# A change to a kernel

A Trainium2 kernel in Tile for eight cores. Each change is traced through the code before it is run; then its result is given, and at the end why.

## The inputs

From the reference program:

~~~python
kernel_name = 'mk_seq_preln_d2_jaxref_r8_ad51bc'
~~~

The reference program's inputs, by name, type and shape, before any split over the cores:

~~~text
L0_attn_x: bfloat16 [2, 1024, 128]
L0_attn_ln_gamma: bfloat16 [128]
L0_attn_ln_beta: bfloat16 [128]
L0_attn_w_qkv: bfloat16 [128, 3072]
L0_attn_w_out: bfloat16 [1024, 128]
L0_ffn_switch_w: bfloat16 [128, 8]
L0_ffn_switch_b: bfloat16 [8]
L0_ffn_w1: bfloat16 [8, 128, 512]
L0_ffn_b1: bfloat16 [8, 512]
L0_ffn_w2: bfloat16 [8, 512, 128]
L0_ffn_b2: bfloat16 [8, 128]
L1_attn_Wq: bfloat16 [128, 128]
L1_attn_bq: bfloat16 [128]
L1_attn_Wk: bfloat16 [128, 128]
L1_attn_bk: bfloat16 [128]
L1_attn_Wv: bfloat16 [128, 128]
L1_attn_bv: bfloat16 [128]
L1_attn_Wo: bfloat16 [128, 128]
L1_attn_bo: bfloat16 [128]
L1_ffn_W_r: bfloat16 [128, 128]
L1_ffn_W_k: bfloat16 [128, 128]
L1_ffn_W_v: bfloat16 [128, 128]
L1_ffn_mu_r: bfloat16 [128]
L1_ffn_mu_k: bfloat16 [128]
~~~

## The kernel

This version passes the check below.

~~~python
import numpy as np
import ml_dtypes
from concourse import mybir, bass
from concourse.libnrt import get_dma_mask_from_physical, logical_to_physical_core_id
ACT = mybir.ActivationFunctionType
ALU = mybir.AluOpType
BF = mybir.dt.bfloat16
F32 = mybir.dt.float32
AX = mybir.AxisListType
POOL = mybir.EngineType.Pool
GROUPS = [list(range(8))]
HALVES = [[0, 1, 2, 3], [4, 5, 6, 7]]
EPS = 1e-5
def input_shard_spec():
    return {"L0_attn_x": ("core_a", None, None)}
def _bf(a):
    return np.ascontiguousarray(a, dtype=np.float32).astype(ml_dtypes.bfloat16)
def _rope_tables():
    inv = 1.0 / 10000.0 ** (np.arange(0, 64, 2, dtype=np.float32) / 64.0)
    pos = np.maximum(np.arange(1024, dtype=np.float32) - 1.0, 0.0)
    ang = inv[:, None] * pos[None, :]
    c, s = np.cos(ang), np.sin(ang)
    cos = np.concatenate([c, c, c, c], 0)
    sin = np.concatenate([-s, s, -s, s], 0)
    return _bf(np.stack([cos, sin], 1))
def _core_consts():
    t = np.zeros((4, 128, 260), np.float32)
    for j in range(4):
        for s in range(4):
            blk = (j + s) % 4
            t[j, :, 32 * s:32 * s + 32] = 1.0 if blk <= j else 0.0
            t[j, :, 128 + 32 * s:128 + 32 * s + 32] = 1.0 if blk <= j - 1 else 0.0
        t[j, :, 256] = 1.0 if j == 3 else 0.0
        t[j, :, 257] = 0.0 if j == 3 else 1.0
        t[j, :, 258] = 0.0 if j == 0 else 1.0
    return _bf(t)
def _consts():
    c = np.zeros((128, 128 + 4 + 128 + 264 + 128), np.float32)
    c[:, 0:128] = np.eye(128)
    for p in range(128):
        c[p, 128 + (p % 32) // 8] = 1.0
    for a in range(4):
        c[:, 132 + 32 * a + 8 * a:132 + 32 * a + 8 * a + 8] = 1.0
    c[:, 260:260 + 231] = 1.0
    c[:, 524:652] = 1.0
    return _bf(c)
def _masks4(src, dsts):
    legal = [get_dma_mask_from_physical(src, d) for d in dsts]
    used, out = 0, [0] * len(dsts)
    for k in sorted(range(len(dsts)), key=lambda i: bin(legal[i]).count("1")):
        free = [e for e in range(16) if (legal[k] & ~used) >> e & 1][:4]
        assert len(free) == 4
        for e in free:
            out[k] |= 1 << e
            used |= 1 << e
    return out
CHUNKS = [(0, 4), (4, 2), (6, 2)]
def kernel(tc, ins, outs):
    nc = tc.nc
    out = outs[0]
    V, S, G, T = nc.vector, nc.scalar, nc.gpsimd, nc.tensor
    x = ins["L0_attn_x"]
    NCH = len(CHUNKS)
    d_rope = nc.inline_tensor(_rope_tables(), name="c_rope")
    d_core = nc.inline_tensor(_core_consts(), name="c_core")
    d_cst = nc.inline_tensor(_consts(), name="c_cst")
    d_idf = nc.inline_tensor(np.eye(128, dtype=np.float32), name="c_idf")
    sb = tc.alloc_tile_pool(name="sb", bufs=1)
    wk = tc.alloc_tile_pool(name="wk", bufs=3)
    psS = tc.alloc_tile_pool(name="psS", bufs=2, space=bass.MemoryType.PSUM)
    psV = tc.alloc_tile_pool(name="psV", bufs=1, space=bass.MemoryType.PSUM)
    psM = tc.alloc_tile_pool(name="psM", bufs=2, space=bass.MemoryType.PSUM)
    def mk(shape, dt, name):
        return sb.tile(shape, dt, name=name)
    def misc(shape, dt=F32):
        return psM.tile(shape, dt, tag="m", name="m")
    S.preload_act_table_set("exp_and_others")
    xa = mk([128, 8, 128], BF, "xa")
    xv = x[0].rearrange("(m p) d -> p m d", p=128)
    nc.sync.dma_start(out=xa[:, 0:4, :], in_=xv[:, 0:4, :])
    nc.scalar.dma_start(out=xa[:, 4:8, :], in_=xv[:, 4:8, :])
    pid = nc.sync.partition_id()
    j = pid % 4
    W = mk([128, 3, 256], BF, "W")
    nc.sync.dma_start(
        out=W[:],
        in_=ins["L0_attn_w_qkv"].rearrange("d (s h c) -> h d s c", s=3, h=4)[bass.ds(j, 1)].squeeze(0),
    )
    cst = mk([128, 652], BF, "cst")
    nc.scalar.dma_start(out=cst[:], in_=d_cst[:, :])
    ident = cst[:, 0:128]
    amask = cst[:, 128:132]
    onesx = cst[:, 132:260]
    ones = cst[:, 524:652]
    gb = mk([128, 2], BF, "gb")
    nc.sync.dma_start(out=gb[:, 0:1], in_=ins["L0_attn_ln_gamma"].rearrange("(d o) -> d o", o=1))
    nc.sync.dma_start(out=gb[:, 1:2], in_=ins["L0_attn_ln_beta"].rearrange("(d o) -> d o", o=1))
    rope = mk([128, 2, 1024], BF, "rope")
    nc.scalar.dma_start(out=rope[:, :, 0:512], in_=d_rope[:, :, 0:512])
    nc.sync.dma_start(out=rope[:, :, 512:1024], in_=d_rope[:, :, 512:1024])
    xov = x[0].rearrange("(m j r) d -> j m r d", m=8, j=4)
    xo = []
    for c, (m0, nm) in enumerate(CHUNKS):
        t = mk([32 * nm, 128], BF, f"xo{c}")
        nc.sync.dma_start(out=t[:], in_=xov[bass.ds(j, 1), m0:m0 + nm].squeeze(0))
        xo.append(t)
    ccst = mk([128, 260], BF, "ccst")
    nc.sync.dma_start(out=ccst[:], in_=d_core[bass.ds(j, 1)].squeeze(0))
    idf = mk([128, 128], F32, "idf")
    nc.sync.dma_start(out=idf[:], in_=d_idf[:, :])
    WO = mk([128, 8, 128], BF, "WO")
    nc.sync.dma_start(out=WO[:], in_=ins["L0_attn_w_out"].rearrange("(k p) d -> p k d", p=128))
    sw = mk([128, 8], BF, "sw")
    nc.sync.dma_start(out=sw[:], in_=ins["L0_ffn_switch_w"][:, :])
    rows = mk([1, 8 + 128], BF, "rows")
    nc.sync.dma_start(out=rows[:, 0:8], in_=ins["L0_ffn_switch_b"].rearrange("(o d) -> o d", o=1))
    nc.sync.dma_start(out=rows[:, 8:136], in_=ins["L1_attn_bo"].rearrange("(o d) -> o d", o=1))
    W1 = mk([128, 8, 512], BF, "W1")
    nc.sync.dma_start(out=W1[:], in_=ins["L0_ffn_w1"].rearrange("e c f -> c e f"))
    B1 = mk([8, 512], BF, "B1")
    nc.sync.dma_start(out=B1[:], in_=ins["L0_ffn_b1"][:, :])
    B2 = mk([8, 128], BF, "B2")
    nc.sync.dma_start(out=B2[:], in_=ins["L0_ffn_b2"][:, :])
    W2 = mk([128, 8, 4, 128], BF, "W2")
    nc.sync.dma_start(
        out=W2[:].rearrange("p e k d -> p (e k) d"),
        in_=ins["L0_ffn_w2"].rearrange("e (k p) d -> p (e k) d", p=128),
    )
    wn = ["L1_attn_Wq", "L1_attn_Wk", "L1_attn_Wv", "L1_attn_Wo", "L1_ffn_W_r", "L1_ffn_W_k", "L1_ffn_W_v"]
    Wraw = mk([128, 7, 128], BF, "Wraw")
    for i, n in enumerate(wn):
        nc.sync.dma_start(out=Wraw[:, i, :], in_=ins[n][:, :])
    cols = mk([128, 5], BF, "cols")
    for i, n in enumerate(["L1_attn_bq", "L1_attn_bk", "L1_attn_bv", "L1_ffn_mu_r", "L1_ffn_mu_k"]):
        nc.sync.dma_start(out=cols[:, i:i + 1], in_=ins[n].rearrange("(d o) -> d o", o=1))
    mhalf = mk([128, 8], F32, "mhalf")
    G.memset(mhalf[:], -0.5)
    VT = mk([128, 8, 4, 65], BF, "VT")
    G.memset(VT[:, :, :, 64:65], 1.0)
    VX = mk([128, 8, 4, 128], BF, "VX")
    V.memset(VX[:], 0.0)
    Wsw = mk([128, 2, 4, 2, 32], BF, "Wsw")
    Wv5 = W[:, 0:2, :].rearrange("p s (h u c) -> p s h u c", h=4, u=2)
    for s in range(2):
        for u in range(2):
            G.tensor_copy(Wsw[:, s, :, u, :], Wv5[:, s, :, 1 - u, :])
    gbf = mk([128, 2], F32, "gbf")
    G.tensor_copy(gbf[:], gb[:])
    xnT = mk([128, 1024], BF, "xnT")
    st = mk([128, 8, 6], F32, "st")
    mv = mk([128, 8, 2], F32, "mv")
    rs = mk([128, 8], F32, "rs")
    vv = mk([128, 8], F32, "vv")
    def ln0(h):
        for m in range(4 * h, 4 * h + 4):
            V.bn_stats(st[:, m, :], xa[:, m, :])
        for m in range(4 * h, 4 * h + 4):
            V.bn_aggr(mv[:, m, :], st[:, m, :])
        V.tensor_scalar(vv[:, 4 * h:4 * h + 4], mv[:, 4 * h:4 * h + 4, 1], 1.0 + EPS, EPS * EPS, ALU.mult, ALU.add)
        G.tensor_tensor(rs[:, 4 * h:4 * h + 4], vv[:, 4 * h:4 * h + 4], mhalf[:, 0:4], ALU.pow)
        pt = misc([128, 4, 128], BF)
        for i in range(4):
            m = 4 * h + i
            xz = wk.tile([128, 128], BF, name="xz")
            e = V if i % 2 == 0 else G
            e.tensor_scalar(xz[:], xa[:, m, :], mv[:, m, 0:1], rs[:, m:m + 1], ALU.subtract, ALU.mult)
            T.transpose(pt[:, i, :], xz[:], ident)
        pf = pt[:].rearrange("p a b -> p (a b)")
        o = 512 * h
        V.tensor_scalar(xnT[:, o:o + 256], pf[:, 0:256], gbf[:, 0:1], gbf[:, 1:2], ALU.mult, ALU.add)
        S.activation(xnT[:, o + 256:o + 512], pf[:, 256:512], ACT.Identity, bias=gbf[:, 1:2], scale=gbf[:, 0:1])
    QT = [mk([128, 1024], BF, f"QT{p}") for p in range(2)]
    KT = [mk([128, 1024], BF, f"KT{p}") for p in range(2)]
    def qk_proj(s, p, h, dst, early=False):
        o = slice(512 * h, 512 * h + 512)
        wa = W[:, s, 128 * p:128 * p + 128]
        wb = Wsw[:, s, 2 * p:2 * p + 2, :, :].rearrange("p h u c -> p (h u c)")
        t1 = wk.tile([128, 2, 512], BF, name="t1")
        if early:
            a = psS.tile([128, 2, 512], F32, name="s")
            T.matmul(a[:, 0, :], wa, xnT[:, o], start=True, stop=True)
            T.matmul(a[:, 1, :], wb, xnT[:, o], start=True, stop=True)
            t0 = wk.tile([128, 2, 512], BF, name="t0")
            for i in range(2):
                S.copy(t0[:, i, :], a[:, i, :])
                V.tensor_mul(t1[:, i, :], t0[:, i, :], rope[:, i, o])
            V.tensor_add(dst[:, o], t1[:, 0, :], t1[:, 1, :])
        else:
            for i, w in enumerate((wa, wb)):
                a = misc([128, 512])
                T.matmul(a[:], w, xnT[:, o], start=True, stop=True)
                V.tensor_mul(t1[:, i, :], a[:], rope[:, i, o])
            G.tensor_add(dst[:, o], t1[:, 0, :], t1[:, 1, :])
    def v_proj(t2_, act=False):
        a = misc([128, 2, 256])
        for i in range(2):
            t = 2 * t2_ + i
            T.matmul(a[:, i, :], xnT[:, 128 * t:128 * t + 128], W[:, 2, :], start=True, stop=True)
        o = VT[:, 2 * t2_:2 * t2_ + 2, :, 0:64]
        i_ = a[:].rearrange("p t (h c) -> p t h c", h=4)
        if act:
            S.copy(o, i_)
        else:
            V.tensor_copy(o, i_)
    ln0(0)
    qk_proj(0, 0, 0, QT[0], early=True)
    qk_proj(1, 0, 0, KT[0], early=True)
    v_proj(0, act=True)
    ln0(1)
    v_proj(1)
    def rest_proj():
        qk_proj(1, 0, 1, KT[0])
        yield
        v_proj(2)
        yield
        v_proj(3)
        yield
        qk_proj(0, 1, 0, QT[1])
        yield
        qk_proj(1, 1, 0, KT[1])
        yield
        qk_proj(1, 1, 1, KT[1])
        yield
        qk_proj(0, 0, 1, QT[0])
        yield
        qk_proj(0, 1, 1, QT[1])
        yield
    WT = mk([128, 7, 128], BF, "WT")
    colf = mk([128, 5], F32, "colf")
    swf = mk([128, 8], F32, "swf")
    onef = mk([1, 128], F32, "onef")
    rowf = mk([1, 136], F32, "rowf")
    iota = mk([128, 8], F32, "iota")
    amf = mk([128, 4], F32, "amf")
    ccf = mk([128, 3], F32, "ccf")
    def consts():
        G.tensor_copy(ccf[:], ccst[:, 256:259])
        G.tensor_copy(amf[:], amask)
        G.tensor_copy(swf[:], sw[:])
        G.memset(onef[:], 1.0)
        G.tensor_copy(rowf[:], rows[:])
        for e in range(8):
            G.memset(iota[:, e:e + 1], float(e))
        yield
        for g0, g1 in ((0, 4), (4, 7)):
            pw = misc([128, 4, 128], BF)
            for i in range(g0, g1):
                T.transpose(pw[:, i - g0, :], Wraw[:, i, :], ident)
            V.tensor_copy(WT[:, g0:g1, :], pw[:, 0:g1 - g0, :])
            yield
        G.tensor_copy(colf[:], cols[:])
        yield
    def group_send(srcs, dst, dst_of):
        with tc.collective(replica_groups=GROUPS, shared_outs=[dst], sems=1, alternate_barrier_sems=True) as cc:
            (r,) = cc.sems
            for arm in tc.SwitchCoreId([POOL], n=128):
                me = arm.logical % 8
                base = arm.logical - me
                g0 = me - me % 4
                phys = [logical_to_physical_core_id(base + g0 + k, node_id_4=arm.node_id_4) for k in range(4)]
                masks = _masks4(arm.pa.phys, phys)
                cc.remote_dma_fused([
                    bass.RemoteDMATransfer(
                        srcs=[bass.Src(srcs(k))],
                        dsts=[bass.Dst(dst_of(me % 4, k), rid=arm.pa.rid, pnc=phys[k] % 8, write_sem=r.sem)],
                        dma_engine_mask=masks[k],
                    )
                    for k in range(4)
                ])
            cc.wait_inc(r, 16, acquire=[dst])
    def layer_norm(xt, n, o):
        s6 = wk.tile([128, 6], F32, name="s6")
        m2 = wk.tile([128, 2], F32, name="m2")
        r1 = wk.tile([128, 1], F32, name="r1")
        ve = wk.tile([128, 1], F32, name="ve")
        V.bn_stats(s6[0:n, :], xt)
        V.bn_aggr(m2[0:n, :], s6[0:n, :])
        V.tensor_scalar(ve[0:n, :], m2[0:n, 1:2], EPS, None, ALU.add)
        G.tensor_tensor(r1[0:n, :], ve[0:n, :], mhalf[0:n, 0:1], ALU.pow)
        V.tensor_scalar(o, xt, m2[0:n, 0:1], r1[0:n, 0:1], ALU.subtract, ALU.mult)
    RC = [[mk([128, 128 * nm], BF, f"R{c}{p}") for p in range(2)] for c, (m0, nm) in enumerate(CHUNKS)]
    def attn_block(c, p):
        m0, nm = CHUNKS[c]
        nq = 128 * nm
        per = 4 // nm
        pv = [psV.tile([128, 4, 65], F32, name=f"pv{a}") for a in range(2)]
        def scores(u):
            s = psS.tile([128, 2, 512], F32, name="s")
            for i in range(per):
                t = per * u + i
                for a in range(2):
                    T.matmul(
                        s[:, a, nq * i:nq * i + nq], KT[p][64 * a:64 * a + 64, 128 * t:128 * t + 128],
                        QT[p][64 * a:64 * a + 64, 128 * m0:128 * m0 + nq],
                        start=True, stop=True, tile_position=(64 * a, 0), skip_group_check=True,
                    )
            pt = wk.tile([128, 2, per, nq], BF, name="pt")
            S.activation(pt[:].rearrange("p a i q -> p a (i q)"), s[:, :, 0:per * nq], ACT.Exp, scale=0.125)
            return pt
        def values(u, pt):
            for i in range(per):
                t = per * u + i
                for a in range(2):
                    for m in range(nm):
                        T.matmul(
                            pv[a][:, m, :], pt[:, a, i, 128 * m:128 * m + 128], VT[:, t, 2 * p + a, :],
                            start=(t == 0 and m == 0), stop=(t == 7), skip_group_check=True,
                        )
        nu = 8 // per
        prev = scores(0)
        for u in range(nu):
            nxt = scores(u + 1) if u + 1 < nu else None
            yield
            values(u, prev)
            prev = nxt
            yield
        cx = wk.tile([128, 4, 2, 64], BF, name="cx")
        for a in range(2):
            rc = wk.tile([128, 4], F32, name="rc")
            V.reciprocal(rc[:, 0:nm], pv[a][:, 0:nm, 64])
            V.tensor_mul(
                cx[:, 0:nm, a, :], pv[a][:, 0:nm, 0:64], rc[:, 0:nm].unsqueeze(2).to_broadcast([128, nm, 64])
            )
        cf = cx[:].rearrange("p m a c -> p (m a c)")
        R = RC[c][p]
        group_send(lambda k: cf[32 * k:32 * k + 32, 0:128 * nm], R[:], lambda me, k: R[32 * me:32 * me + 32, :])
        yield
    x2 = [mk([32 * nm, 128], F32, f"x2{c}") for c, (m0, nm) in enumerate(CHUNKS)]
    pay = [mk([128, 34 * nm], BF, f"pay{c}") for c, (m0, nm) in enumerate(CHUNKS)]
    HT = [mk([128, 4, 34 * nm], BF, f"HT{c}") for c, (m0, nm) in enumerate(CHUNKS)]
    halo_src = mk([128, 2, 9], BF, "halo_src")
    V.memset(halo_src[:, :, 0:1], 0.0)
    def tail(c, idle):
        m0, nm = CHUNKS[c]
        n = 32 * nm
        def evac(o, i, alt):
            if idle and alt:
                S.copy(o, i)
            else:
                V.tensor_copy(o, i)
        po = misc([128, 128])
        k = 0
        for p in range(2):
            pt = misc([128, 4, 128], BF)
            for m in range(nm):
                T.transpose(pt[:, m, :], RC[c][p][:, 128 * m:128 * m + 128], ident)
            ct = wk.tile([128, 4, 4, 32], BF, name="ct")
            V.tensor_copy(
                ct[:, :, 0:nm, :].rearrange("p h m r -> p m h r"),
                pt[:, 0:nm, :].rearrange("p m (h r) -> p m h r", h=4),
            )
            for hg in range(4):
                T.matmul(
                    po[0:n, :], ct[:, hg, 0:nm, :].rearrange("p m r -> p (m r)"), WO[:, 2 * hg + p, :],
                    start=(k == 0), stop=(k == 7), skip_group_check=True,
                )
                k += 1
            yield
        x1 = wk.tile([128, 128], F32, name="x1")[0:n, :]
        V.tensor_add(x1, po[0:n, :], xo[c][:])
        tt = wk.tile([128, 128], F32, name="tt")[0:n, :]
        layer_norm(x1, n, tt)
        tb = wk.tile([128, 128], BF, name="tb")[0:n, :]
        G.tensor_copy(tb, tt)
        yield
        ptf = misc([128, 128])
        T.transpose(ptf[:, 0:n], tt, idf[0:n, 0:n])
        tTf = wk.tile([128, 128], F32, name="tTf")
        V.tensor_copy(tTf[:, 0:n], ptf[:, 0:n])
        pl = misc([128, 8])
        T.matmul(pl[0:n, :], tTf[:, 0:n], swf[:], start=True, stop=False)
        T.matmul(pl[0:n, :], onef[:, 0:n], rowf[:, 0:8], start=False, stop=True)
        lg = wk.tile([128, 8], F32, name="lg")[0:n, :]
        V.tensor_copy(lg, pl[0:n, :])
        mx = wk.tile([128, 8], F32, name="mx")[0:n, :]
        ix = wk.tile([128, 8], mybir.dt.uint32, name="ix")[0:n, :]
        V.max_with_indices(mx, ix, lg)
        ixf = wk.tile([128, 1], F32, name="ixf")[0:n, :]
        V.tensor_copy(ixf, ix[:, 0:1])
        mask = wk.tile([128, 8], BF, name="mask")[0:n, :]
        V.tensor_scalar(mask, iota[0:n, :], ixf, None, ALU.is_equal)
        yield
        dm = wk.tile([128, 8, 128], BF, name="dm")
        te = wk.tile([128, 8, 128], BF, name="te")
        for h in range(2):
            e0 = slice(4 * h, 4 * h + 4)
            V.tensor_mul(
                dm[0:n, e0, 0:n], ident[0:n, 0:n].unsqueeze(1).to_broadcast([n, 4, n]),
                mask[:, e0].unsqueeze(2).to_broadcast([n, 4, n]),
            )
            pe = misc([128, 4, 128])
            T.matmul(pe[:, :, 0:n], tb, dm[0:n, e0, 0:n], start=True, stop=True)
            evac(te[:, e0, 0:n], pe[:, :, 0:n], h == 0)
        nm_ = wk.tile([128, 1], F32, name="nm")[0:n, :]
        G.tensor_scalar(nm_, mx[:, 0:1], -1.0, None, ALU.mult)
        ex = wk.tile([128, 8], F32, name="ex")[0:n, :]
        den = wk.tile([128, 1], F32, name="den")[0:n, :]
        S.activation(ex, lg, ACT.Exp, bias=nm_, accum_out=den)
        gate = wk.tile([128, 1], F32, name="gate")[0:n, :]
        V.reciprocal(gate, den)
        gm = wk.tile([128, 8], F32, name="gm")[0:n, :]
        G.tensor_scalar(gm, mask, gate, 0.5, ALU.mult, ALU.mult)
        pm = misc([8, 128], BF)
        T.transpose(pm[:, 0:n], mask, ident[0:n, 0:n])
        mT = wk.tile([8, 128], BF, name="mT")[:, 0:n]
        V.tensor_copy(mT, pm[:, 0:n])
        yield
        pb = misc([128, 128])
        T.matmul(pb[0:n, :], mT, B2[:], start=True, stop=True)
        xc = x2[c][:]
        V.scalar_tensor_tensor(xc, pb[0:n, :], gate, x1, ALU.mult, ALU.add)
        gl = wk.tile([128, 4, 128], BF, name="gl")
        for h in range(2):
            ph = misc([128, 2, 128])
            for f2 in range(2):
                f = 2 * h + f2
                for e in range(8):
                    T.matmul(
                        ph[:, f2, 0:n], W1[:, e, 128 * f:128 * f + 128], te[:, e, 0:n], start=(e == 0), stop=False
                    )
                T.matmul(ph[:, f2, 0:n], B1[:, 128 * f:128 * f + 128], mT, start=False, stop=True)
                if f2 == 0:
                    yield
            xh = wk.tile([128, 2, 128], BF, name="xh")[:, :, 0:n]
            evac(xh, ph[:, :, 0:n], True)
            sq = wk.tile([128, 2, 128], BF, name="sq")[:, :, 0:n]
            V.tensor_mul(sq, xh, xh)
            V.tensor_scalar(sq, sq, 0.044715, 1.0, ALU.mult, ALU.add)
            V.tensor_mul(sq, sq, xh)
            th = wk.tile([128, 2, 128], BF, name="th")[:, :, 0:n]
            S.activation(th, sq, ACT.Tanh, scale=0.7978845608028654)
            V.scalar_tensor_tensor(gl[:, 2 * h:2 * h + 2, 0:n], th, 1.0, xh, ALU.add, ALU.mult)
            yield
        for h in range(2):
            py = misc([128, 4, 128])
            for f in range(4):
                T.matmul(
                    py[0:n].rearrange("p e d -> p (e d)"), gl[:, f, 0:n], W2[:, 4 * h:4 * h + 4, f, :],
                    start=(f == 0), stop=(f == 3),
                )
            for e in range(4):
                V.scalar_tensor_tensor(xc, py[0:n, e, :], gm[:, 4 * h + e:4 * h + e + 1], xc, ALU.mult, ALU.add)
            yield
        x2b = wk.tile([128, 128], BF, name="x2b")[0:n, :]
        G.tensor_copy(x2b, xc)
        h2 = wk.tile([128, 128], BF, name="h2")[0:n, :]
        layer_norm(xc, n, h2)
        pt = misc([128, 2, 128], BF)
        T.transpose(pt[:, 1, 0:n], x2b, ident[0:n, 0:n])
        T.transpose(pt[:, 0, 0:n], h2, ident[0:n, 0:n])
        pc = pay[c]
        hl = halo_src[:, :, m0 + 1:m0 + nm + 1]
        V.tensor_copy(hl, pt[:, :, 0:n].rearrange("p u (m r) -> p u m r", r=32)[:, :, :, 31])
        hs = wk.tile([128, 2, 4], F32, name="hs")[:, :, 0:nm]
        V.tensor_scalar(hs, halo_src[:, :, m0:m0 + nm], ccf[:, 0:1], None, ALU.mult)
        V.scalar_tensor_tensor(
            pc[:, n:n + 2 * nm].rearrange("p (u m) -> p u m", u=2), hl, ccf[:, 1:2], hs, ALU.mult, ALU.add
        )
        evac(pc[:, 0:n], pt[:, 0, 0:n], True)
        yield
        H = HT[c]
        group_send(lambda k: pc[:], H[:], lambda me, k: H[:, (me - k) % 4, :])
        yield
    Q4 = [mk([128, 4, 33 * nm], BF, f"Q4{c}") for c, (m0, nm) in enumerate(CHUNKS)]
    K1 = mk([128, 8, 128], BF, "K1")
    KA = mk([128, 8, 128], BF, "KA")
    KB = mk([128, 8, 128], BF, "KB")
    VM = mk([128, 8, 128], BF, "VM")
    VXv = VX[:].rearrange("p t a (g b d) -> p t a g b d", g=4, b=4)
    def prep(c, idle):
        m0, nm = CHUNKS[c]
        n = 32 * nm
        H = HT[c]
        ms = slice(m0, m0 + nm)
        pk = misc([128, 4, 128])
        T.matmul(pk[:, :, 0:n], WT[:, 1, :], H[:, :, 0:n], start=True, stop=True)
        ko = K1[:, ms, :].rearrange("p m (s r) -> p s m r", s=4)
        ki = pk[:, :, 0:n].rearrange("p s (m r) -> p s m r", r=32)
        if idle:
            S.activation(ko[:, 0:2], ki[:, 0:2], ACT.Identity, bias=colf[:, 1:2])
            V.tensor_scalar(ko[:, 2:4], ki[:, 2:4], colf[:, 1:2], None, ALU.add)
        else:
            V.tensor_scalar(ko, ki, colf[:, 1:2], None, ALU.add)
        yield
        pq = misc([128, 4, 33])
        T.matmul(pq[:, 0:nm, 1:33], WT[:, 0, :], H[:, 0, 0:n], start=True, stop=True, skip_group_check=True)
        T.matmul(pq[:, 0:nm, 0], WT[:, 0, :], H[:, 3, n:n + nm], start=True, stop=True, skip_group_check=True)
        for a in range(4):
            V.tensor_scalar(
                Q4[c][:, a, :], pq[:, 0:nm, :].rearrange("p m r -> p (m r)"), colf[:, 0:1], amf[:, a:a + 1],
                ALU.add, ALU.mult,
            )
        yield
        V.tensor_mul(KA[:, ms, :], K1[:, ms, :], ccst[:, 0:128].unsqueeze(1).to_broadcast([128, nm, 128]))
        (V if idle else G).tensor_mul(
            KB[:, ms, :], K1[:, ms, :], ccst[:, 128:256].unsqueeze(1).to_broadcast([128, nm, 128])
        )
        yield
        pvv = misc([128, 4, 128])
        for m in range(nm):
            for s in range(4):
                T.matmul(
                    pvv[32 * s:32 * s + 32, m, :], H[:, s, 32 * m:32 * m + 32], WT[:, 2, :],
                    start=True, stop=True, tile_position=(0, 32 * s), skip_group_check=True,
                )
        if idle:
            S.copy(VM[:, ms, :], pvv[:, 0:nm, :])
        else:
            V.tensor_copy(VM[:, ms, :], pvv[:, 0:nm, :])
        Vv = VM[:, ms, :].rearrange("p t (g a d) -> p t g a d", g=4, a=4)
        for a in range(4):
            (V if idle or a % 2 else G).tensor_copy(VXv[:, ms, a, :, a, :], Vv[:, :, :, a, :])
        yield
    nd = []
    started = set()
    def pv_mm(o, bank, quads, lhs, rhs, tp):
        st_ = any((bank, q) not in started for q in quads)
        started.update((bank, q) for q in quads)
        T.matmul(o, lhs, rhs, start=st_, stop=False, tile_position=tp, skip_group_check=True)
    def window(c):
        if not nd:
            nd.extend(psV.tile([128, 264], F32, name=f"pv{a}") for a in range(2))
        num, dnm = nd
        m0, nm = CHUNKS[c]
        items = [(t, m) for t in range(m0 + nm) for m in range(max(t, m0), m0 + nm)]
        chunks = [items[i:i + 3] for i in range(0, len(items), 3)]
        def runs_of(ch):
            runs, i = [], 0
            while i < len(ch):
                k = i
                while k + 1 < len(ch) and ch[k + 1][0] == ch[i][0]:
                    k += 1
                runs.append((ch[i][0], ch[i][1], k - i + 1, i))
                i = k + 1
            return runs
        def scores(ch, gp):
            s = psS.tile([128, 2, 512], F32, name="s")
            sv = s[:, :, 0:396].rearrange("p g (a c) -> p g a c", a=4)
            for t, m, k, off in runs_of(ch):
                parts = [(K1, 33 * (m - m0), 33 * off, 33 * k)]
                if m == t:
                    q0 = 33 * (m - m0)
                    parts = [(KA, q0 + 1, 33 * off + 1, 32), (KB, q0, 33 * off, 1)]
                    if k > 1:
                        parts.append((K1, q0 + 33, 33 * off + 33, 33 * (k - 1)))
                for lhs, q0, o0, w in parts:
                    for gi in range(2):
                        g = 2 * gp + gi
                        T.matmul(
                            sv[:, gi, :, o0:o0 + w], lhs[32 * g:32 * g + 32, t, :],
                            Q4[c][32 * g:32 * g + 32, :, q0:q0 + w],
                            start=True, stop=True, tile_position=(32 * g, 0), skip_group_check=True,
                        )
            w = 33 * len(ch)
            pt = wk.tile([128, 2, 4, 99], BF, name="pt1")
            S.activation(pt[:, :, :, 0:w], sv[:, :, :, 0:w], ACT.Exp, scale=float(8.0 ** -0.5))
            return pt
        def values(ch, gp, pt):
            for t, m, k, off in runs_of(ch):
                for a in range(4):
                    r = pt[:, :, a, 33 * off:33 * (off + k)]
                    for gi in range(2):
                        g = 2 * gp + gi
                        pv_mm(
                            num[32 * g:32 * g + 32, 33 * m:33 * (m + k)], 0, [g],
                            VX[:, t, a, 32 * g:32 * g + 32], r[:, gi, :], (0, 32 * g),
                        )
                    for gi in range(2):
                        g = (2 * gp + gi + 2) % 4
                        pv_mm(
                            dnm[32 * g:32 * g + 32, 33 * m:33 * (m + k)], 1, [g],
                            onesx[:, 32 * a:32 * a + 32], r[:, gi, :], (0, 32 * g),
                        )
        work = [(ch, gp) for ch in chunks for gp in range(2)]
        prev = scores(*work[0])
        for i, (ch, gp) in enumerate(work):
            nxt = scores(*work[i + 1]) if i + 1 < len(work) else None
            yield
            values(ch, gp, prev)
            prev = nxt
            yield
    def masked(c):
        num, dnm = nd
        m0, nm = CHUNKS[c]
        for t in range(m0 + 1, 8):
            hi = min(t, m0 + nm)
            o = slice(33 * m0, 33 * hi)
            rhs = cst[:, 260:260 + 33 * (hi - m0)]
            pv_mm(num[:, o], 0, range(4), VM[:, t, :], rhs, None)
            pv_mm(dnm[:, o], 1, range(4), ones, rhs, None)
        yield
    bob = rows[:, 8:136]
    qd = [nc.sync, nc.scalar]
    def finish(c):
        num, dnm = nd
        m0, nm = CHUNKS[c]
        n, w = 32 * nm, 33 * nm
        o = slice(33 * m0, 33 * m0 + w)
        rd = wk.tile([128, 132], F32, name="rd")[:, 0:w]
        V.reciprocal(rd[0:64], dnm[64:128, o])
        V.reciprocal(rd[64:128], dnm[0:64, o])
        V.tensor_mul(rd, num[:, o], rd)
        rv = rd.rearrange("p (m r) -> p m r", r=33)
        c8 = wk.tile([128, 4], BF, name="c8")[:, 0:nm]
        V.tensor_scalar(c8, rv[:, :, 0], colf[:, 2:3], None, ALU.add)
        cT = wk.tile([128, 128], BF, name="cT")[:, 0:n]
        V.tensor_scalar(cT.rearrange("p (m r) -> p m r", r=32), rv[:, :, 1:33], colf[:, 2:3], None, ALU.add)
        h3T = wk.tile([128, 4, 33], BF, name="h3T")[:, 0:nm, :]
        yield
        p8 = misc([4, 128])[0:nm, :]
        T.matmul(p8, c8, WT[:, 3, :], start=True, stop=False)
        T.matmul(p8, HT[c][:, 3, n + nm:n + 2 * nm], ident, start=False, stop=False)
        T.matmul(p8, ones[0:1, 0:nm], bob, start=False, stop=True)
        px = misc([128, 128])[0:n, :]
        T.matmul(px, cT, WT[:, 3, :], start=True, stop=False)
        T.matmul(px, ones[0:1, 0:n], bob, start=False, stop=True)
        x8 = wk.tile([4, 128], F32, name="x8")[0:nm, :]
        V.tensor_copy(x8, p8)
        x3 = wk.tile([128, 128], F32, name="x3")[0:n, :]
        V.tensor_add(x3, px, x2[c][:])
        h3 = wk.tile([128, 128], BF, name="h3")[0:n, :]
        layer_norm(x3, n, h3)
        h8 = wk.tile([4, 128], BF, name="h8")[0:nm, :]
        layer_norm(x8, nm, h8)
        yield
        pt = misc([128, 128], BF)[:, 0:n]
        T.transpose(pt, h3, ident[0:n, 0:n])
        V.tensor_copy(h3T[:, :, 1:33], pt.rearrange("p (m r) -> p m r", r=32))
        p8t = misc([128, 4], BF)[:, 0:nm]
        T.transpose(p8t, h8, ident[0:nm, 0:nm])
        if m0 == 0:
            V.tensor_scalar(h3T[:, 0:1, 0], p8t[:, 0:1], ccf[:, 2:3], None, ALU.mult)
            V.tensor_copy(h3T[:, 1:nm, 0], p8t[:, 1:nm])
        else:
            V.tensor_copy(h3T[:, :, 0], p8t)
        dx = wk.tile([128, 4, 32], BF, name="dx")[:, 0:nm, :]
        V.tensor_sub(dx, h3T[:, :, 1:33], h3T[:, :, 0:32])
        xr = wk.tile([128, 128], BF, name="xr")[:, 0:n]
        xk = wk.tile([128, 128], BF, name="xk")[:, 0:n]
        for dst, i in ((xk, 4), (xr, 3)):
            V.scalar_tensor_tensor(
                dst.rearrange("p (m r) -> p m r", r=32), dx, colf[:, i:i + 1], h3T[:, :, 0:32], ALU.mult, ALU.add
            )
        yield
        pk = misc([128, 128])[:, 0:n]
        T.matmul(pk, WT[:, 5, :], xk, start=True, stop=True)
        pr = misc([128, 128])[0:n, :]
        T.matmul(pr, xr, WT[:, 4, :], start=True, stop=True)
        rl = wk.tile([128, 128], F32, name="rl")[:, 0:n]
        V.tensor_scalar(rl, pk, 0.0, None, ALU.max)
        ka = wk.tile([128, 128], BF, name="ka")[:, 0:n]
        V.tensor_mul(ka, rl, rl)
        sg = wk.tile([128, 128], F32, name="sg")[0:n, :]
        S.activation(sg, pr, ACT.Tanh, scale=0.5)
        G.tensor_scalar(sg, sg, 0.5, 0.5, ALU.mult, ALU.add)
        yield
        pw = misc([128, 128])[0:n, :]
        T.matmul(pw, ka, WT[:, 6, :], start=True, stop=True)
        V.tensor_mul(sg, sg, pw)
        fin = mk([n, 128], BF, f"fin{c}")
        V.tensor_add(fin[:], sg, x3)
        yield
        allo = mk([n, 8, 128], BF, f"allo{c}")
        with tc.collective(replica_groups=GROUPS, shared_outs=[allo[:]], sems=1) as cc:
            (r,) = cc.sems
            inc = cc.remote_dma_broadcast_einops(allo[:], fin[:], remote_sem=r, repeat="R p f -> S p R f")
            cc.wait_inc(r, inc, acquire=[allo[:]])
        av = allo[:].rearrange("p (b j) d -> p b j d", b=2)
        ov = out.rearrange("b (m j r) d -> b m r j d", m=8, j=4)
        i = 0
        for m in range(nm):
            for b in range(2):
                qd[i % 2].dma_start(out=ov[b, m0 + m], in_=av[32 * m:32 * m + 32, b])
                i += 1
        yield
    def chain(*gs):
        for g in gs:
            yield from g
    def run(g):
        for _ in g:
            pass
    def weave(main, side, ratio=1):
        side_on = True
        for _ in main:
            for _ in range(ratio):
                if side_on and next(side, 1) == 1:
                    side_on = False
        return side
    def both(*gs):
        gs = list(gs)
        while gs:
            for g in list(gs):
                if next(g, 1) == 1:
                    gs.remove(g)
                else:
                    yield
    side = chain(rest_proj(), consts())
    weave(chain(attn_block(0, 0), attn_block(0, 1)), side)
    run(side)
    side = chain(tail(0, False), prep(0, False))
    a = attn_block(1, 0)
    for _ in range(4):
        next(a)
    weave(chain(a, attn_block(1, 1)), side)
    side = chain(side, tail(1, True), prep(1, True))
    weave(chain(attn_block(2, 0), attn_block(2, 1)), side)
    t2 = chain(tail(2, True), prep(2, True))
    weave(window(0), both(side, t2))
    run(side)
    weave(window(1), t2)
    run(t2)
    side = chain(masked(0), finish(0), masked(1), finish(1), masked(2))
    weave(window(2), side)
    run(side)
    run(finish(2))
    for pool in (psM, psV, psS, wk, sb):
        pool.release()
~~~

## The check

Each version is built for the chip and then run in the instruction-level simulator with its race detector on. The run must end, and the outputs must be finite and agree with the reference within bounds. A version can fail by a data race, a semaphore race, a deadlock, NaN or inf, wrong values, a read of memory that it has not written, or a refusal by the build. The simulator fills memory that was never written with NaN and refuses most reads of bytes that still belong to an earlier tile. Tile gives a tile its slot at its first write; tiles of one tag take their slots in the order in which the code first writes them, while other ready work may be reordered; a deadlock over slots is found when the kernel is built. The race detector takes semaphore waits and drains, with what follows from them, as order. Queue order serves between TensorE's matmuls and transposes, except in the row-tile case below; on another engine it does not order a compute instruction's write after an earlier compute instruction's read, whatever the distance. It also counts as data races, when nothing orders them, two engines on one PSUM bank and 32-partition quadrant, reads included; two matmuls from different row tiles of one tiling mode into one bank and quadrant; and two Pool instructions in which different Q7 cores both read or both write the same 16 partitions, the cores being counted from each operand's start partition. A wait on an engine's compute instruction covers its earlier compute instructions. Most reads of SBUF or PSUM bytes last written under another tensor's name are refused, padding included.

## Change 1, to the kernel above

~~~diff
--- before.py
+++ after.py
@@ -74,10 +74,14 @@
         return sb.tile(shape, dt, name=name)
     def misc(shape, dt=F32):
         return psM.tile(shape, dt, tag="m", name="m")
-    S.preload_act_table_set("exp_and_others")
+    sched = tc.manual_schedule(
+        engines={mybir.EngineType.PE, mybir.EngineType.Activation, mybir.EngineType.DVE}
+    )
+    sched.__enter__()
     xa = mk([128, 8, 128], BF, "xa")
     xv = x[0].rearrange("(m p) d -> p m d", p=128)
-    nc.sync.dma_start(out=xa[:, 0:4, :], in_=xv[:, 0:4, :])
+    nc.sync.dma_start(out=xa[:, 0:2, :], in_=xv[:, 0:2, :])
+    nc.scalar.dma_start(out=xa[:, 2:4, :], in_=xv[:, 2:4, :])
     nc.scalar.dma_start(out=xa[:, 4:8, :], in_=xv[:, 4:8, :])
     pid = nc.sync.partition_id()
     j = pid % 4
@@ -133,6 +137,7 @@
     cols = mk([128, 5], BF, "cols")
     for i, n in enumerate(["L1_attn_bq", "L1_attn_bk", "L1_attn_bv", "L1_ffn_mu_r", "L1_ffn_mu_k"]):
         nc.sync.dma_start(out=cols[:, i:i + 1], in_=ins[n].rearrange("(d o) -> d o", o=1))
+    S.preload_act_table_set("exp_and_others")
     mhalf = mk([128, 8], F32, "mhalf")
     G.memset(mhalf[:], -0.5)
     VT = mk([128, 8, 4, 65], BF, "VT")
@@ -145,52 +150,67 @@
         for u in range(2):
             G.tensor_copy(Wsw[:, s, :, u, :], Wv5[:, s, :, 1 - u, :])
     gbf = mk([128, 2], F32, "gbf")
-    G.tensor_copy(gbf[:], gb[:])
+    S.copy(gbf[:], gb[:])
     xnT = mk([128, 1024], BF, "xnT")
     st = mk([128, 8, 6], F32, "st")
     mv = mk([128, 8, 2], F32, "mv")
     rs = mk([128, 8], F32, "rs")
     vv = mk([128, 8], F32, "vv")
-    def ln0(h):
+    nb = mk([128, 8], F32, "nb")
+    def ln0_stats(h):
+        hs = slice(4 * h, 4 * h + 4)
         for m in range(4 * h, 4 * h + 4):
             V.bn_stats(st[:, m, :], xa[:, m, :])
         for m in range(4 * h, 4 * h + 4):
             V.bn_aggr(mv[:, m, :], st[:, m, :])
-        V.tensor_scalar(vv[:, 4 * h:4 * h + 4], mv[:, 4 * h:4 * h + 4, 1], 1.0 + EPS, EPS * EPS, ALU.mult, ALU.add)
-        G.tensor_tensor(rs[:, 4 * h:4 * h + 4], vv[:, 4 * h:4 * h + 4], mhalf[:, 0:4], ALU.pow)
-        pt = misc([128, 4, 128], BF)
+        V.tensor_scalar(vv[:, hs], mv[:, hs, 1], 1.0 + EPS, EPS * EPS, ALU.mult, ALU.add)
+        G.tensor_tensor(rs[:, hs], vv[:, hs], mhalf[:, 0:4], ALU.pow)
+    xzs = {}
+    def ln0_scale(h):
+        hs = slice(4 * h, 4 * h + 4)
+        V.scalar_tensor_tensor(nb[:, hs], mv[:, hs, 0], -1.0, rs[:, hs], ALU.mult, ALU.mult)
         for i in range(4):
             m = 4 * h + i
-            xz = wk.tile([128, 128], BF, name="xz")
-            e = V if i % 2 == 0 else G
-            e.tensor_scalar(xz[:], xa[:, m, :], mv[:, m, 0:1], rs[:, m:m + 1], ALU.subtract, ALU.mult)
-            T.transpose(pt[:, i, :], xz[:], ident)
+            xz = xzs[m] = mk([128, 128], BF, f"xz{m}")
+            if i < 2:
+                V.tensor_scalar(xz[:], xa[:, m, :], mv[:, m, 0:1], rs[:, m:m + 1], ALU.subtract, ALU.mult)
+            else:
+                S.activation(xz[:], xa[:, m, :], ACT.Identity, bias=nb[:, m:m + 1], scale=rs[:, m:m + 1])
+    def ln0_out(h):
+        pt = misc([128, 4, 128], BF)
+        for i in (0, 2, 1, 3):
+            T.transpose(pt[:, i, :], xzs[4 * h + i][:], ident)
         pf = pt[:].rearrange("p a b -> p (a b)")
         o = 512 * h
         V.tensor_scalar(xnT[:, o:o + 256], pf[:, 0:256], gbf[:, 0:1], gbf[:, 1:2], ALU.mult, ALU.add)
         S.activation(xnT[:, o + 256:o + 512], pf[:, 256:512], ACT.Identity, bias=gbf[:, 1:2], scale=gbf[:, 0:1])
     QT = [mk([128, 1024], BF, f"QT{p}") for p in range(2)]
     KT = [mk([128, 1024], BF, f"KT{p}") for p in range(2)]
-    def qk_proj(s, p, h, dst, early=False):
+    def qk_proj(s, p, h, dst, early=True):
         o = slice(512 * h, 512 * h + 512)
         wa = W[:, s, 128 * p:128 * p + 128]
         wb = Wsw[:, s, 2 * p:2 * p + 2, :, :].rearrange("p h u c -> p (h u c)")
         t1 = wk.tile([128, 2, 512], BF, name="t1")
-        if early:
-            a = psS.tile([128, 2, 512], F32, name="s")
-            T.matmul(a[:, 0, :], wa, xnT[:, o], start=True, stop=True)
-            T.matmul(a[:, 1, :], wb, xnT[:, o], start=True, stop=True)
-            t0 = wk.tile([128, 2, 512], BF, name="t0")
-            for i in range(2):
-                S.copy(t0[:, i, :], a[:, i, :])
-                V.tensor_mul(t1[:, i, :], t0[:, i, :], rope[:, i, o])
-            V.tensor_add(dst[:, o], t1[:, 0, :], t1[:, 1, :])
-        else:
-            for i, w in enumerate((wa, wb)):
-                a = misc([128, 512])
-                T.matmul(a[:], w, xnT[:, o], start=True, stop=True)
-                V.tensor_mul(t1[:, i, :], a[:], rope[:, i, o])
-            G.tensor_add(dst[:, o], t1[:, 0, :], t1[:, 1, :])
+        a = psS.tile([128, 2, 512], F32, name="s")
+        T.matmul(a[:, 0, :], wa, xnT[:, o], start=True, stop=True)
+        T.matmul(a[:, 1, :], wb, xnT[:, o], start=True, stop=True)
+        t0 = wk.tile([128, 2, 512], BF, name="t0")
+        for i in range(2):
+            S.copy(t0[:, i, :], a[:, i, :])
+            V.tensor_mul(t1[:, i, :], t0[:, i, :], rope[:, i, o])
+        V.tensor_add(dst[:, o], t1[:, 0, :], t1[:, 1, :])
+    def qk_late(s, p, h, dst):
+        o = slice(512 * h, 512 * h + 512)
+        wa = W[:, s, 128 * p:128 * p + 128]
+        wb = Wsw[:, s, 2 * p:2 * p + 2, :, :].rearrange("p h u c -> p (h u c)")
+        t1 = wk.tile([128, 2, 512], BF, name="t1")
+        for i, w in enumerate((wa, wb)):
+            a = misc([128, 512])
+            T.matmul(a[:], w, xnT[:, o], start=True, stop=True)
+            V.tensor_mul(t1[:, i, :], a[:], rope[:, i, o])
+            if i == 1:
+                (V if (s, p, h) == (1, 0, 1) else G).tensor_add(dst[:, o], t1[:, 0, :], t1[:, 1, :])
+            yield
     def v_proj(t2_, act=False):
         a = misc([128, 2, 256])
         for i in range(2):
@@ -202,29 +222,30 @@
             S.copy(o, i_)
         else:
             V.tensor_copy(o, i_)
-    ln0(0)
+    ln0_stats(0)
+    ln0_stats(1)
+    ln0_scale(0)
+    ln0_out(0)
     qk_proj(0, 0, 0, QT[0], early=True)
     qk_proj(1, 0, 0, KT[0], early=True)
     v_proj(0, act=True)
-    ln0(1)
-    v_proj(1)
     def rest_proj():
-        qk_proj(1, 0, 1, KT[0])
+        ln0_scale(1)
+        yield
+        ln0_out(1)
+        yield
+        yield from qk_late(1, 0, 1, KT[0])
+        v_proj(1)
         yield
         v_proj(2)
         yield
         v_proj(3)
         yield
-        qk_proj(0, 1, 0, QT[1])
-        yield
-        qk_proj(1, 1, 0, KT[1])
-        yield
-        qk_proj(1, 1, 1, KT[1])
-        yield
-        qk_proj(0, 0, 1, QT[0])
-        yield
-        qk_proj(0, 1, 1, QT[1])
-        yield
+        yield from qk_late(0, 1, 0, QT[1])
+        yield from qk_late(1, 1, 0, KT[1])
+        yield from qk_late(1, 1, 1, KT[1])
+        yield from qk_late(0, 0, 1, QT[0])
+        yield from qk_late(0, 1, 1, QT[1])
     WT = mk([128, 7, 128], BF, "WT")
     colf = mk([128, 5], F32, "colf")
     swf = mk([128, 8], F32, "swf")
@@ -234,11 +255,11 @@
     amf = mk([128, 4], F32, "amf")
     ccf = mk([128, 3], F32, "ccf")
     def consts():
-        G.tensor_copy(ccf[:], ccst[:, 256:259])
-        G.tensor_copy(amf[:], amask)
-        G.tensor_copy(swf[:], sw[:])
+        V.tensor_copy(ccf[:], ccst[:, 256:259])
+        V.tensor_copy(amf[:], amask)
+        V.tensor_copy(swf[:], sw[:])
         G.memset(onef[:], 1.0)
-        G.tensor_copy(rowf[:], rows[:])
+        V.tensor_copy(rowf[:], rows[:])
         for e in range(8):
             G.memset(iota[:, e:e + 1], float(e))
         yield
@@ -248,7 +269,7 @@
                 T.transpose(pw[:, i - g0, :], Wraw[:, i, :], ident)
             V.tensor_copy(WT[:, g0:g1, :], pw[:, 0:g1 - g0, :])
             yield
-        G.tensor_copy(colf[:], cols[:])
+        V.tensor_copy(colf[:], cols[:])
         yield
     def group_send(srcs, dst, dst_of):
         with tc.collective(replica_groups=GROUPS, shared_outs=[dst], sems=1, alternate_barrier_sems=True) as cc:
@@ -278,6 +299,20 @@
         V.tensor_scalar(ve[0:n, :], m2[0:n, 1:2], EPS, None, ALU.add)
         G.tensor_tensor(r1[0:n, :], ve[0:n, :], mhalf[0:n, 0:1], ALU.pow)
         V.tensor_scalar(o, xt, m2[0:n, 0:1], r1[0:n, 0:1], ALU.subtract, ALU.mult)
+    def ln_steps(xt, n, o, extra=None):
+        s6 = wk.tile([128, 6], F32, name="s6")
+        m2 = wk.tile([128, 2], F32, name="m2")
+        r1 = wk.tile([128, 1], F32, name="r1")
+        ve = wk.tile([128, 1], F32, name="ve")
+        V.bn_stats(s6[0:n, :], xt)
+        V.bn_aggr(m2[0:n, :], s6[0:n, :])
+        V.tensor_scalar(ve[0:n, :], m2[0:n, 1:2], EPS, None, ALU.add)
+        G.tensor_tensor(r1[0:n, :], ve[0:n, :], mhalf[0:n, 0:1], ALU.pow)
+        if extra:
+            extra()
+        yield
+        V.tensor_scalar(o, xt, m2[0:n, 0:1], r1[0:n, 0:1], ALU.subtract, ALU.mult)
+        yield
     RC = [[mk([128, 128 * nm], BF, f"R{c}{p}") for p in range(2)] for c, (m0, nm) in enumerate(CHUNKS)]
     def attn_block(c, p):
         m0, nm = CHUNKS[c]
@@ -338,8 +373,7 @@
                 S.copy(o, i)
             else:
                 V.tensor_copy(o, i)
-        po = misc([128, 128])
-        k = 0
+        cts = []
         for p in range(2):
             pt = misc([128, 4, 128], BF)
             for m in range(nm):
@@ -349,24 +383,27 @@
                 ct[:, :, 0:nm, :].rearrange("p h m r -> p m h r"),
                 pt[:, 0:nm, :].rearrange("p m (h r) -> p m h r", h=4),
             )
+            cts.append(ct)
+            yield
+        po = misc([128, 128])
+        for p in range(2):
             for hg in range(4):
                 T.matmul(
-                    po[0:n, :], ct[:, hg, 0:nm, :].rearrange("p m r -> p (m r)"), WO[:, 2 * hg + p, :],
-                    start=(k == 0), stop=(k == 7), skip_group_check=True,
+                    po[0:n, :], cts[p][:, hg, 0:nm, :].rearrange("p m r -> p (m r)"), WO[:, 2 * hg + p, :],
+                    start=(hg + p == 0), stop=(hg + p == 4), skip_group_check=True,
                 )
-                k += 1
-            yield
         x1 = wk.tile([128, 128], F32, name="x1")[0:n, :]
         V.tensor_add(x1, po[0:n, :], xo[c][:])
+        yield
         tt = wk.tile([128, 128], F32, name="tt")[0:n, :]
-        layer_norm(x1, n, tt)
+        yield from ln_steps(x1, n, tt)
         tb = wk.tile([128, 128], BF, name="tb")[0:n, :]
-        G.tensor_copy(tb, tt)
-        yield
+        V.tensor_copy(tb, tt)
         ptf = misc([128, 128])
         T.transpose(ptf[:, 0:n], tt, idf[0:n, 0:n])
         tTf = wk.tile([128, 128], F32, name="tTf")
         V.tensor_copy(tTf[:, 0:n], ptf[:, 0:n])
+        yield
         pl = misc([128, 8])
         T.matmul(pl[0:n, :], tTf[:, 0:n], swf[:], start=True, stop=False)
         T.matmul(pl[0:n, :], onef[:, 0:n], rowf[:, 0:8], start=False, stop=True)
@@ -388,28 +425,30 @@
                 dm[0:n, e0, 0:n], ident[0:n, 0:n].unsqueeze(1).to_broadcast([n, 4, n]),
                 mask[:, e0].unsqueeze(2).to_broadcast([n, 4, n]),
             )
+        nm_ = wk.tile([128, 1], F32, name="nm")[0:n, :]
+        V.tensor_scalar(nm_, mx[:, 0:1], -1.0, None, ALU.mult)
+        yield
+        pes = []
+        for h in range(2):
+            e0 = slice(4 * h, 4 * h + 4)
             pe = misc([128, 4, 128])
             T.matmul(pe[:, :, 0:n], tb, dm[0:n, e0, 0:n], start=True, stop=True)
             evac(te[:, e0, 0:n], pe[:, :, 0:n], h == 0)
-        nm_ = wk.tile([128, 1], F32, name="nm")[0:n, :]
-        G.tensor_scalar(nm_, mx[:, 0:1], -1.0, None, ALU.mult)
+            yield
         ex = wk.tile([128, 8], F32, name="ex")[0:n, :]
         den = wk.tile([128, 1], F32, name="den")[0:n, :]
         S.activation(ex, lg, ACT.Exp, bias=nm_, accum_out=den)
-        gate = wk.tile([128, 1], F32, name="gate")[0:n, :]
-        V.reciprocal(gate, den)
-        gm = wk.tile([128, 8], F32, name="gm")[0:n, :]
-        G.tensor_scalar(gm, mask, gate, 0.5, ALU.mult, ALU.mult)
         pm = misc([8, 128], BF)
         T.transpose(pm[:, 0:n], mask, ident[0:n, 0:n])
         mT = wk.tile([8, 128], BF, name="mT")[:, 0:n]
         V.tensor_copy(mT, pm[:, 0:n])
-        yield
-        pb = misc([128, 128])
-        T.matmul(pb[0:n, :], mT, B2[:], start=True, stop=True)
-        xc = x2[c][:]
-        V.scalar_tensor_tensor(xc, pb[0:n, :], gate, x1, ALU.mult, ALU.add)
+        gate = wk.tile([128, 1], F32, name="gate")[0:n, :]
+        V.reciprocal(gate, den)
+        gm = wk.tile([128, 8], F32, name="gm")[0:n, :]
+        V.tensor_scalar(gm, mask, gate, 0.5, ALU.mult, ALU.mult)
+        yield
         gl = wk.tile([128, 4, 128], BF, name="gl")
+        xhs, ths = [], []
         for h in range(2):
             ph = misc([128, 2, 128])
             for f2 in range(2):
@@ -427,10 +466,18 @@
             V.tensor_mul(sq, xh, xh)
             V.tensor_scalar(sq, sq, 0.044715, 1.0, ALU.mult, ALU.add)
             V.tensor_mul(sq, sq, xh)
+            yield
             th = wk.tile([128, 2, 128], BF, name="th")[:, :, 0:n]
             S.activation(th, sq, ACT.Tanh, scale=0.7978845608028654)
-            V.scalar_tensor_tensor(gl[:, 2 * h:2 * h + 2, 0:n], th, 1.0, xh, ALU.add, ALU.mult)
-            yield
+            xhs.append(xh)
+            ths.append(th)
+        pb = misc([128, 128])
+        T.matmul(pb[0:n, :], mT, B2[:], start=True, stop=True)
+        xc = x2[c][:]
+        V.scalar_tensor_tensor(xc, pb[0:n, :], gate, x1, ALU.mult, ALU.add)
+        for h in range(2):
+            V.scalar_tensor_tensor(gl[:, 2 * h:2 * h + 2, 0:n], ths[h], 1.0, xhs[h], ALU.add, ALU.mult)
+        yield
         for h in range(2):
             py = misc([128, 4, 128])
             for f in range(4):
@@ -442,13 +489,13 @@
                 V.scalar_tensor_tensor(xc, py[0:n, e, :], gm[:, 4 * h + e:4 * h + e + 1], xc, ALU.mult, ALU.add)
             yield
         x2b = wk.tile([128, 128], BF, name="x2b")[0:n, :]
-        G.tensor_copy(x2b, xc)
         h2 = wk.tile([128, 128], BF, name="h2")[0:n, :]
-        layer_norm(xc, n, h2)
+        yield from ln_steps(xc, n, h2, lambda: V.tensor_copy(x2b, xc))
         pt = misc([128, 2, 128], BF)
         T.transpose(pt[:, 1, 0:n], x2b, ident[0:n, 0:n])
         T.transpose(pt[:, 0, 0:n], h2, ident[0:n, 0:n])
         pc = pay[c]
+        evac(pc[:, 0:n], pt[:, 0, 0:n], True)
         hl = halo_src[:, :, m0 + 1:m0 + nm + 1]
         V.tensor_copy(hl, pt[:, :, 0:n].rearrange("p u (m r) -> p u m r", r=32)[:, :, :, 31])
         hs = wk.tile([128, 2, 4], F32, name="hs")[:, :, 0:nm]
@@ -456,8 +503,6 @@
         V.scalar_tensor_tensor(
             pc[:, n:n + 2 * nm].rearrange("p (u m) -> p u m", u=2), hl, ccf[:, 1:2], hs, ALU.mult, ALU.add
         )
-        evac(pc[:, 0:n], pt[:, 0, 0:n], True)
-        yield
         H = HT[c]
         group_send(lambda k: pc[:], H[:], lambda me, k: H[:, (me - k) % 4, :])
         yield
@@ -509,7 +554,7 @@
             V.tensor_copy(VM[:, ms, :], pvv[:, 0:nm, :])
         Vv = VM[:, ms, :].rearrange("p t (g a d) -> p t g a d", g=4, a=4)
         for a in range(4):
-            (V if idle or a % 2 else G).tensor_copy(VXv[:, ms, a, :, a, :], Vv[:, :, :, a, :])
+            V.tensor_copy(VXv[:, ms, a, :, a, :], Vv[:, :, :, a, :])
         yield
     nd = []
     started = set()
@@ -652,7 +697,7 @@
         V.tensor_mul(ka, rl, rl)
         sg = wk.tile([128, 128], F32, name="sg")[0:n, :]
         S.activation(sg, pr, ACT.Tanh, scale=0.5)
-        G.tensor_scalar(sg, sg, 0.5, 0.5, ALU.mult, ALU.add)
+        V.tensor_scalar(sg, sg, 0.5, 0.5, ALU.mult, ALU.add)
         yield
         pw = misc([128, 128])[0:n, :]
         T.matmul(pw, ka, WT[:, 6, :], start=True, stop=True)
@@ -670,7 +715,7 @@
         i = 0
         for m in range(nm):
             for b in range(2):
-                qd[i % 2].dma_start(out=ov[b, m0 + m], in_=av[32 * m:32 * m + 32, b])
+                (qd[i % 2] if c == NCH - 1 else nc.sync).dma_start(out=ov[b, m0 + m], in_=av[32 * m:32 * m + 32, b])
                 i += 1
         yield
     def chain(*gs):
@@ -694,24 +739,26 @@
                     gs.remove(g)
                 else:
                     yield
+    def skip(n):
+        for _ in range(n):
+            yield
     side = chain(rest_proj(), consts())
     weave(chain(attn_block(0, 0), attn_block(0, 1)), side)
     run(side)
-    side = chain(tail(0, False), prep(0, False))
-    a = attn_block(1, 0)
-    for _ in range(4):
-        next(a)
-    weave(chain(a, attn_block(1, 1)), side)
-    side = chain(side, tail(1, True), prep(1, True))
+    side = chain(skip(6), tail(0, False))
+    weave(chain(attn_block(1, 0), attn_block(1, 1)), side)
+    side = both(chain(side, prep(0, False)), chain(skip(6), tail(1, True)))
     weave(chain(attn_block(2, 0), attn_block(2, 1)), side)
-    t2 = chain(tail(2, True), prep(2, True))
-    weave(window(0), both(side, t2))
-    run(side)
+    t2 = chain(skip(4), tail(2, True), prep(2, True))
+    s1 = chain(side, prep(1, True))
+    weave(window(0), both(s1, t2))
+    run(s1)
     weave(window(1), t2)
     run(t2)
     side = chain(masked(0), finish(0), masked(1), finish(1), masked(2))
     weave(window(2), side)
     run(side)
     run(finish(2))
+    sched.__exit__(None, None, None)
     for pool in (psM, psV, psS, wk, sb):
         pool.release()
~~~

### Trace

1. Hunks in order.
 - `tc.manual_schedule` over PE, Activation and DVE; xa's first load split in two; the activation table preload moved.
 - gbf copied on ScalarE; ln0 split into `ln0_stats`, `ln0_scale`, `ln0_out`, with new tiles nb and xz0..xz7.
 - qk_proj reduced to its psS form; qk_late added, on tag "m" of psM; rest_proj reordered.
 - consts copies moved from Pool to VectorE; `ln_steps` added as a generator.
 - tail re-cut with more yields; lists cts, xhs, ths; gate, gm, pb and gl moved; evac of pay moved earlier.
 - prep's VX copies and finish's sg op moved to VectorE; output DMA queue choice changed.
 - The driver: `skip(n)`, new `both` and `chain` nesting, and the `weave` calls.

2. The load split: `xa[:, 0:2]`, `xa[:, 2:4]` and `xa[:, 4:8]` cover all eight blocks under one name. Each `bn_stats` reads one block, and Tile generates the waits. This closes.

3. New operands. `scalar_tensor_tensor(nb[:, hs], mv[:, hs, 0], -1.0, rs[:, hs], ...)` gives -mean*rstd in fp32 SBUF. Identity with scale rs and bias nb then gives (x-mean)*rstd, equal to the VectorE form. nb, rs and gbf are written before their readers in trace order. The moved Pool work touches SBUF only, and VectorE may do it. This closes.

4. Does attention block (0,0) find its projections? In `weave`, side call k follows main call k. The side calls are: 1 ln0_scale(1), 2 ln0_out(1), 3 and 4 qk_late for KT[0] half 1, 5 v_proj(1), 6 v_proj(2), 7 v_proj(3), 8 and 9 QT[1] half 0, 10 to 13 KT[1], 14 to 17 the QT second halves. `scores(4)` runs in main call 7, after side call 6, so KT[0] half 1 exists. `values(2)` runs in main call 6, after side call 5, so VT tiles 2 and 3 exist. `values(4)` runs in call 10 and block (0,1) starts in call 18, both late enough. The producers come first here, in one case by exactly one call.

5. tail's sums: `start=(hg + p == 0)` is true only at p=0, hg=0; `stop=(hg + p == 4)` is true only at p=1, hg=3. That is one group of eight matmuls in po. The moved gl and pb read xhs, ths, mT and gate, all produced earlier in the same tail. This closes.

6. Yields of the new tail: ct twice (1, 2); x1 (3); ln_steps (4, 5); tTf (6); mask (7); dm and nm_ (8); pe twice (9, 10); gm (11); h=0: after f2=0 (12), after sq (13); h=1: 14, 15; gl (16); py twice (17, 18); ln_steps (19, 20); after group_send (21). So tail takes 21 calls, and call 22 on `chain(tail, prep)` is the first to run any of prep.

7. Main yields of a chunk 1 or 2 attention block: nm=2, per = 4//2 = 2, nu = 8//2 = 4. The loop yields twice per u, so 8, plus one after group_send, so 9. Two blocks give 18 side calls.

8. First weave with `side = chain(skip(6), tail(0, False))`: 18 calls, 6 spent in skip, 12 in tail(0). It stops at yield 12, inside ph of h=0, with one "m" slot held.

9. Second weave with `side = both(chain(side, prep(0, False)), chain(skip(6), tail(1, True)))`. The body of both is `if next(g, 1) == 1: gs.remove(g)` and `else: yield`, inside the loop over g. One call on both therefore advances one generator, not both. The 18 calls split into 9 for X = chain(tail 0 rest, prep 0) and 9 for Y = chain(skip(6), tail 1). X covers tail(0) yields 13 (first call), 17 (fifth, middle) and 21 (ninth, last). Y spends 6 in skip and reaches tail(1) yield 3. Neither generator ends early, so no call is handed over. No `run(side)` follows this weave.

10. Slot question: could "m" block? While X holds ph across yields 12 to 13 and 14 to 15, Y is in skip, so the other slot is free. Two ct of tail(1) coexist with none of tail(0). No cycle arises up to this point.

11. State entering `weave(window(0), both(s1, t2))`: prep(0) has executed no line. Is anything of it needed at once? `for _ in main` calls next(window(0)) before any side call. That call appends nd, forms chunks and runs `prev = scores(*work[0])`. For m0=0 the items begin (0,0), (0,1), (0,2), so t=0, m=0, k=3, off=0. The parts are KA with columns 1..32, KB with column 0 and K1 with the remaining 66. The matmul takes `lhs[32 * g:32 * g + 32, t, :]` with `Q4[c][32 * g:32 * g + 32, :, q0:q0 + w]`.

12. Who writes those bytes? K1, KA, KB and Q4[0] are made by mk outside, without a memset. K1's only writes are `ko` in prep, KA's and KB's the tensor_mul lines of prep, and Q4's the four `V.tensor_scalar` lines of prep. `V.memset(VX[:], 0.0)` covers VX alone. Thus the first scores matmul reads KA[0:32, 0, :] and Q4[0][0:32, :, 1:33] before any write in trace order. Tile derives order from the traced accesses, so the later prep(0) can only be a write after this read; nothing brings it forward.

13. Does the next side call help? After the first main yield, both(s1, t2) advances s1 once, which starts prep(0) with K1 only. work[0] and work[1] have already been read by then, and KA comes two X calls later still. The gap is several steps, not one.

14. Remaining places, briefly. tail(2) could gain on tail(1) in this weave, because s1 is itself a both while t2 moves at full rate; this lies after the read of step 11. The changed output queue only reorders the issue of independent stores.

15. Weighing. The early arithmetic and the first weave hold up. The read of KA, KB, K1 and Q4[0] ahead of prep(0) does not depend on scheduling, since it is fixed by the Python trace order. The forecast is a read of tiles never written, at the first scores of window(0). The form could be a builder refusal, but the underlying fault is the unwritten read.

Verdict before the run: it reads memory that it has not written, or goes out of bounds (chance of passing: 5 in 100).

### Result

The version read memory that it had not written, or went out of bounds.

~~~text
concourse.bass_interp.WorkerFailure: Worker process crashed during simulation: 1 (exit code 1), 4 (exit code 1), 6 (exit code 1), 8 (exit code 1)
Worker 1 raised RuntimeError: Attempt to read data for sbuf tensor KA_279 (id: 76) accessed memory that's uninitialized
(The other workers' errors are in this exception's `raised`, and on stderr.)
~~~

## Trying a fix

Steps 9 to 12 found this fault: `KA_279` is `KA`, the tile whose `KA[0:32, 0, :]` the first scores of `window(0)` read while `prep(0, False)` is untraced. The repair exhausts that chain before the window; `window(1)` and `window(2)` already have `run(s1)` and `run(t2)`.

~~~diff
--- before.py
+++ after.py
@@ -748,6 +748,8 @@
     side = chain(skip(6), tail(0, False))
     weave(chain(attn_block(1, 0), attn_block(1, 1)), side)
-    side = both(chain(side, prep(0, False)), chain(skip(6), tail(1, True)))
+    s0 = chain(side, prep(0, False))
+    side = both(s0, chain(skip(6), tail(1, True)))
     weave(chain(attn_block(2, 0), attn_block(2, 1)), side)
+    run(s0)
     t2 = chain(skip(4), tail(2, True), prep(2, True))
     s1 = chain(side, prep(1, True))
~~~

`run(s0)` traces all four steps of prep(0) before `window(0)`; `both` then drops the spent generator. Tail(1), paused at yield 3, holds no "m" slot. In `window(0)` tail(1) reaches yield 11 and tail(2) yield 4, with at most two tiles of a wk tag live against three slots. `run(s1)` completes tail(1) and prep(1) before `window(1)`. What remains is a fault later in the kernel, which the first run never reached. Chance of passing: 85 in 100.

The patched version passed the check.

The run confirms that the order now holds on the traced program, with no later fault behind the first; nothing was run on a chip. It does not prove the slot counts of the forecast, only that no deadlock arose. The patch cures the fault. It gives up any weaving of `prep(0, False)` with attention or window steps. Cutting the `skip(6)` in front of tail(0) to at most `skip(2)`, which leaves the chain its 21 + 4 = 25 calls before `window(0)`, is another place to mend, untested.

## Why change 1 failed

Tile keeps conflicting accesses in traced order, so a write traced after a read cannot be brought before it. That rule is Tile's; the call counts come from the code.

The earlier kernel also had no drain before window(0). There its 13-yield tail and 4-yield prep(0) needed 17 of 14 + 18 = 32 side calls.

A chip would be harmed too (not run): TensorE would compute scores from bytes that prep(0) had not yet produced.

The trace in hindsight. The forecast was right, by the right cause. Step 9 decided it, with the counts of steps 6 to 8; steps 11 and 12 carried it to the read. Step 14's "full rate" is loose: by step 9, `both(s1, t2)` gives t2 only every other call. The message settles the doubt in step 15 whether "The form could be a builder refusal": the build succeeded and the simulator stopped at the read. Only worker 1's error is printed, so the same tile is not confirmed for workers 4, 6 and 8, though the same trace makes it likely. Step 14's worry about tail(2) gaining on tail(1) was left open by the failing run. In the patched version tail(1) enters `weave(window(0), ...)` at yield 3 and gets all of s1's calls, and that version passed.

To carry over. When a change adds yields or nests `both` in a woven driver, recount how many side calls each generator really gets, and check that the segment that writes each tile is traced before the segment that reads it, counting that `weave` runs the main generator first. The writing may come after the consumer's first `next`, as in step 4, if it still comes before the read.
